# A change to a kernel

A Trainium2 kernel in raw Bass. Each change is traced through the code before it is run; then its result is given, and at the end why.

## The inputs

From the reference program:

~~~python
kernel_name = 'mk_cond_resid_d4_seqx_r8_238b59'
~~~

The reference program's inputs, by name, type and shape:

~~~text
x: float32 [8, 128, 512]
itok_B_0_7: int32 [8]
itok_B_2_6: int32 [8]
itok_B_0_15: int32 [8]
itok_Bx16_0_63: int32 [8, 16]
itok_B_207_1644: int32 [8]
L0_cond_W: float32 [512, 512]
L0_cond_Wr: float32 [8, 512]
L0_cond_A: float32 [8, 16, 512]
L0_cond_B: float32 [8, 512, 16]
L1_cond_W_gate: float32 [1376, 512]
L1_cond_W_up: float32 [1376, 512]
L1_cond_W_down: float32 [512, 1376]
L1_cond_A_gate: float32 [1, 16, 16, 512]
L1_cond_B_gate: float32 [1, 16, 1376, 16]
L1_cond_A_up: float32 [1, 16, 16, 512]
L1_cond_B_up: float32 [1, 16, 1376, 16]
L1_cond_A_down: float32 [1, 16, 16, 1376]
L1_cond_B_down: float32 [1, 16, 512, 16]
L2_cond_weight: float32 [16, 512, 512]
L3_cond_Wq: float32 [4096, 512]
L3_cond_Wk: float32 [1024, 512]
L3_cond_Wv: float32 [1024, 512]
L3_cond_Wo: float32 [512, 4096]
L3_cond_q_norm_w: float32 [128]
L3_cond_k_norm_w: float32 [128]
L3_cond_k_cache: float32 [64, 32, 8, 128]
L3_cond_v_cache: float32 [64, 32, 8, 128]
~~~

## The kernel

This version passes the check below. Parts that the changes do not touch are left out, as marked.

~~~python
import math
from contextlib import ExitStack
import concourse.bass as bass
from concourse import mybir
ALU = mybir.AluOpType
ACT = mybir.ActivationFunctionType
AX = mybir.AxisListType
F32 = mybir.dt.float32
F32R = mybir.dt.float32r
F16 = mybir.dt.float16
BF16 = mybir.dt.bfloat16
I32 = mybir.dt.int32
P = 128
NB, T, D = 8, 128, 512
NT = NB * T
HALF = NT // 2
KD = D // P
E, R = 8, 16
F = 1376
FT = -(-F // P)
FP = FT * P
HK, REP, DH = 8, 4, 128
PAGE, NPAGE = 32, 16
CACHED = PAGE * NPAGE
KEYS = CACHED + T
KT = KEYS // P
HB = 2
BLOCKS = HK // HB
STEPS = BLOCKS * NB
GROUPS = STEPS * HB
SCALE = 1.0 / math.sqrt(DH)
EPS = 1e-6
TWO_PI = 2 * math.pi
PI_A = 6.28125
PI_B = 0.0019350051879882812
PI_C = TWO_PI - PI_A - PI_B
ROUND = 12582912.0
NEG = -1e30
def build(nc, a, out, x3_dram, turn_dram):
    ds = bass.ds
    base = 16512
    KB = 1024
# ... lines 43 to 45 left out
        def take(self, name, shape, dt=F32):
            size = 2 if dt in (F16, BF16) else 4
            for n in shape[1:]:
                size *= n
            t = nc.alloc_sbuf_tensor_at(name, shape, dt, offset=self.at)
            self.at += -(-size // 32) * 32
            assert self.at <= self.end, name
            return t
    at = [base]
    def region(size):
        at[0] += size
        return at[0] - size
    r_xa, r_xb, r_acc, r_rope, r_kv = (region(16 * KB) for _ in range(5))
    r_w = region(80 * KB)
    r_arena = region(38 * KB + 512)
# ... lines 61 to 67 left out
    kc = [kv.take(f"kc{i}", [P, NPAGE, HB, PAGE]) for i in range(2)]
    vc = [kv.take(f"vc{i}", [P, CACHED // P, HB * DH]) for i in (1, 0)][::-1]
    w3 = Region(r_w, 80 * KB)
    W3 = {"wq": (KD, HB * REP * DH), "wkv": (KD, 2 * HB * DH), "wo": (HB * REP, D)}
    w3_at, set_size = {}, 0
    for name, (rows, cols) in W3.items():
        w3_at[name] = set_size
        set_size += rows * cols
    w3_all = w3.take("w3_all", [P, 2, set_size])
    r_w1 = r_w + 4 * set_size
    def w3_set(name, which):
        rows, cols = W3[name]
        one = w3_all[:, which, w3_at[name]:w3_at[name] + rows * cols]
        if len(one.shape) == 3:
            one = one.rearrange("p o n -> p (o n)")
        return one.rearrange("p (k n) -> p k n", n=cols)
    small = Region(r_small, nc.sbuf_usable_end - r_small)
    ident = small.take("ident", [P, P])
    iota = small.take("iota", [P, CACHED], F16)
# ... lines 87 to 104 left out
    q_raw = small.take("q_raw", [P, REP, DH])
    ar = Region(r_arena, 38 * KB + 512)
    prob = [ar.take(f"prob{i}", [P, REP, KEYS]) for i in range(2)]
    o_t = [ar.take(f"o_t{i}", [P, REP, T]) for i in range(2)]
    q_t = [ar.take(f"q_t{i}", [P, REP, T]) for i in range(2)]
    k_new = [ar.take(f"k_new{i}", [P, HB, T]) for i in range(2)]
    x_now = [ar.take(f"x_now{i}", [P, KD, T]) for i in range(2)]
    k_rot = ar.take("k_rot", [P, HB, DH])
    junk = ar.take("junk", [P, 2, DH], BF16)
    part_sk = ar.take("part_sk", [P, HB, DH])
    ov = Region(r_xa, 16 * KB)
    pt_h, pt_l = ([ov.take(f"pt_{n}{i}", [P, REP * T], F32R) for i in range(2)] for n in "hl")
    part_c = ov.take("part_c", [P, REP, DH])
    part_s = ov.take("part_s", [P, REP, DH])
    q_rot = ov.take("q_rot", [P, REP, DH])
    ov = Region(r_rope, 16 * KB)
    turn = [ov.take(f"turn{i}", [P, 4, DH]) for i in range(2)]
    q_h, q_l = ([ov.take(f"q_{n}{i}", [P, REP, T], F32R) for i in range(2)] for n in "hl")
    vn_h, vn_l = ([ov.take(f"vn_{n}{i}", [P, HB, DH], F32R) for i in range(2)] for n in "hl")
    ov = Region(r_xb, 16 * KB)
# ... lines 125 to 140 left out
        z.take(n, [P, NB, E]) for n in ("logit", "cand", "one1", "one2", "less", "gates", "lang"))
    top1, top2, pick, gap, e_gap, g1, g2 = (
        z.take(n, [P, NB]) for n in ("top1", "top2", "pick", "gap", "e_gap", "g1", "g2"))
# ... lines 144 to 159 left out
          Region(r_arena + 16 * KB, 8 * KB).take("w2_1", [P, KD, D])]
    y = Region(r_arena + 24 * KB, 4 * KB)
    x_sum = [y.take(f"x_sum{i}", [P, KD, T]) for i in range(2)]
    with ExitStack() as ctx:
        ps = ctx.enter_context(nc.psum_tensor("ps", [P, 8, 512], F32))
        s_ps = ps[:, 0:4, :].rearrange("p (s b) n -> p s (b n)", s=2)
        PT, OB, PJ = (4, 5), 6, 7
        def sem(name):
            return ctx.enter_context(nc.semaphore(name))
# ... lines 169 to 171 left out
        gu_loaded = [sem(f"gu_loaded{i}") for i in range(2)]
        down_loaded = [sem(f"down_loaded{i}") for i in range(2)]
        w2_loaded = [sem(f"w2_loaded{i}") for i in range(2)]
        w3_loaded = sem("w3_loaded")
        k_loaded, v_loaded = ([sem(f"{n}_loaded{i}") for i in range(2)] for n in "kv")
        stored, passed = sem("stored"), sem("passed")
        pool_step, dve_step, act_step = sem("pool_step"), sem("dve_step"), sem("act_step")
# ... lines 179 to 188 left out
            sem("l2_out"), sem("x3_summed"), sem("x3_turned"), sem("acc_ready"))
        mask_ready = sem("mask_ready")
        tables_stored = sem("tables_stored")
        x3_stored, step_loaded = ([sem(f"{n}{i}") for i in range(2)] for n in ("x3_stored", "step_loaded"))
        kc_high, kc_low, vc_high, vc_low = sem("kc_high"), sem("kc_low"), sem("vc_high"), sem("vc_low")
        vn_high, vn_low, q_low = sem("vn_high"), sem("vn_low"), sem("q_low")
        kv_projected, q_projected = sem("kv_projected"), sem("q_projected")
# ... lines 196 to 201 left out
        pt_full, pt_high, pt_low, pv_done = sem("pt_full"), sem("pt_high"), sem("pt_low"), sem("pv_done")
        o_taken, out_projected, out_added = sem("o_taken"), sem("out_projected"), sem("out_added")
        def wait(eng, s, v):
            if not (isinstance(v, int) and v <= 0):
                eng.wait_ge(s, v)
        def settle(eng, n):
            if not isinstance(n, int):
                eng.sem_inc(passed)
        def over_steps(eng, step):
            step(0, 0, False)
            step(1, 1, False)
            with eng.Fori(1, STEPS // 2 - 1) as c:
                step(2 * c, 0, False)
                step(2 * c + 1, 1, False)
            step(STEPS - 2, 0, False)
            step(STEPS - 1, 1, True)
        def over_hidden(eng, tile):
            tile(0, 0)
            tile(1, 1)
            with eng.Fori(1, FT // 2) as c:
                tile(2 * c, 0)
                tile(2 * c + 1, 1)
            tile(FT - 1, 0)
        def over_batches(eng, batch):
            batch(0, 0)
            batch(1, 1)
            with eng.Fori(1, NB // 2) as c:
                batch(2 * c, 0)
                batch(2 * c + 1, 1)
        def more(n, ahead):
            return not isinstance(n, int) or n + ahead < STEPS
        def key_tile(t):
            return (t - 1) % KT
        block = ctx.enter_context(nc.Block())
        @block.sync
        def _(sp):
# ... lines 238 to 253 left out
            def load_gu(f, par):
                wait(sp, up_done, 2 * f - 2)
                sp.dma_start(w_gu[par][:], a["w_gu"][ds(f, 1)].rearrange("o p g k n -> (o p) g k n")
                             ).then_inc(gu_loaded[par], 16)
            def load_w3(k):
                for name in W3:
                    sp.dma_start(w3_set(name, k % 2), a[name][k]).then_inc(w3_loaded, 16)
            load_gu(0, 0)
            load_gu(1, 1)
            load_w3(0)
            with sp.Fori(1, FT // 2) as c:
                load_gu(2 * c, 0)
                load_gu(2 * c + 1, 1)
            load_gu(FT - 1, 0)
            def load_w2(b, par):
                wait(sp, l2_out, b - 1)
                row = sp.value_load(ids[0:1, ds(NB + b, 1)], min_val=0, max_val=15)
                sp.dma_start(w2[par][:], a["w2"][ds(row, 1)].rearrange("o p k n -> (o p) k n")
                             ).then_inc(w2_loaded[par], 16)
# ... lines 273 to 301 left out
                load_w2(2 * c, 0)
                load_w2(2 * c + 1, 1)
            sp.wait_ge(l1_out, 2 * KD)
            sp.wait_ge(tables_stored, 64)
            sp.wait_ge(x3_stored[0], 16 * NB // 2)
            def load_step(m, par):
                wait(sp, q_projected, 2 * m - 2)
                settle(sp, m)
                wait(sp, q_roped, 2 * m - 2)
                settle(sp, m)
                b, k = m % NB, m // NB
                sp.dma_start(x_now[par][:], x3_dram[ds(b, 1)].rearrange("o p k t -> (o p) k t")).then_inc(step_loaded[par], 16)
                sp.dma_start(turn[par][:], turn_dram[ds(b, 1)].rearrange("o p f d -> (o p) f d")).then_inc(step_loaded[par], 16)
                if not (isinstance(m, int) and m < 1):
                    load_keys(m, par)
                    load_values(m, par)
            load_step(0, 0)
            sp.wait_ge(x3_stored[1], 16 * NB // 2)
            load_step(1, 1)
            for k in range(1, BLOCKS):
                sp.wait_ge(w3_loaded, 48 * k)
                wait(sp, out_projected, 16 * (k - 1))
                load_w3(k)
                with sp.Fori(4 * (k - 1) + 1, 4 * k + 1 if k < BLOCKS - 1 else STEPS // 2) as c:
                    load_step(2 * c, 0)
                    load_step(2 * c + 1, 1)
            sp.wait_ge(out_added, GROUPS)
            sp.dma_start(out, acc[:]).then_inc(stored, 16)
            sp.wait_ge(stored, 16)
        @block.gpsimd
        def _(pool):
# ... lines 333 to 381 left out
                pool.tensor_scalar(rs_q[:, s], ms[:], -1.0, 1.0, ALU.mult, ALU.mult).then_inc(rstd_ready, 1)
            def sine_q(m, par, s):
                pool.wait_ge(q_raw_ready, 2 * m + s + 1)
                wait(pool, q_roped, 2 * m + s)
                settle(pool, m)
                pool.tensor_tensor(part_s[:], q_raw[:], turn[par][:, 1:2, :].to_broadcast([P, REP, DH]), ALU.mult
                                   ).then_inc(q_sine, 1)
# ... lines 389 to 393 left out
            def low_k(m, par, s):
                pool.wait_ge(kc_high, 2 * m + s + 1)
                wait(pool, scored, 8 * m + 4 * s - 4)
                pool.tensor_tensor(k_l[s][:], kc[par][:, :, s, :], k_h[s][:].bitcast(F32), ALU.subtract).then_inc(kc_low, 1)
            def low_v(m, par, s):
                pool.wait_ge(vc_high, 2 * m + s + 1)
                wait(pool, pv_done, KT * (2 * m + s - 1))
                pool.tensor_tensor(v_l[s][:], vc[par][:, :, s * DH:(s + 1) * DH], v_h[s][:].bitcast(F32), ALU.subtract
                                   ).then_inc(vc_low, 1)
            low_k(0, 0, 0)
            low_k(0, 0, 1)
            rstd_k(0)
            sine_q(0, 0, 0)
# ... lines 407 to 424 left out
                if k:
                    rstd_q(k[0], k[2])
                scale_probs(j, s, 2)
            def step(n, par, last):
                m, j = n + 1, 2 * n + 1
                half(j, 1, (n, par, 1), (m, 1 - par, 0) if not last else None)
                half(j + 1, 0, (m, 1 - par, 0) if not last else None, (m, 1 - par, 1) if not last else None)
            over_steps(pool, step)
        @block.tensor
        def _(pe):
# ... lines 435 to 519 left out
            def turn_x(b, par):
                pe.wait_ge(x3_summed, b + 1)
                wait(pe, acc_ready, b - 1)
                for k in range(KD):
                    mm = pe.transpose(ps[:, 6 + par, k * P:(k + 1) * P], x_sum[par][:, k], ident[:])
                mm.then_inc(x3_turned, 1)
            def layer2(b, par):
                adapter(b, par)
                turn_x(b, par)
            over_batches(pe, layer2)
            pe.wait_ge(acc_ready, NB)
            def project_kv(m, par):
                blk = m // NB
                pe.wait_ge(w3_loaded, 48 * (blk + 1))
                pe.wait_ge(step_loaded[par], 32 * (m // 2 + 1))
                wait(pe, q_taken, 2 * m)
                for k in range(KD):
                    mm = pe.matmul(ps[:, PJ], x_now[par][:, k], w_block("wkv", blk)[:, k, :], start=k == 0, stop=k == KD - 1)
                mm.then_inc(kv_projected, 1)
            def w_block(name, blk):
                return w3_set(name, ds(blk % 2, 1) if not isinstance(blk, int) else blk % 2)
            def project_q(m, par, s, k0, k1):
                if k0 == 0:
                    if s == 0 and isinstance(m, int) and m < 2:
                        pe.wait_ge(k_raw_ready, m + 1)
                        pe.wait_ge(vn_low, m + 1)
                    wait(pe, out_added, 2 * m - 2 + s)
                    if m_is_first(m) and s == 1:
                        pe.wait_ge(k_taken, 1)
                for k in range(k0, k1):
                    mm = pe.matmul(ps[:, PJ], x_now[par][:, k],
                                   w_block("wq", m // NB)[:, k, s * REP * DH:(s + 1) * REP * DH],
                                   start=k == 0, stop=k == KD - 1)
                if k1 == KD:
                    mm.then_inc(q_projected, 1)
            def m_is_first(m):
                return isinstance(m, int) and m == 0
# ... lines 557 to 562 left out
            def turn_q(m, s):
                pe.wait_ge(q_raw_ready, 2 * m + s + 1)
                pe.wait_ge(q_roped, 2 * m + s + 1)
                for h in range(REP):
                    mm = pe.transpose(ps[:, PJ, h * T:(h + 1) * T], q_rot[:, h], ident[:])
                mm.then_inc(q_turned, 1)
# ... lines 569 to 602 left out
                pe.matmul(ps[:, OB], vl, pt_h[x][:], start=False, stop=False)
                pe.wait_ge(pt_low, KT * i + t + 1)
                pe.matmul(ps[:, OB], vh, pt_l[x][:], start=False, stop=t == KT - 1).then_inc(pv_done, 1)
            def project_out(i, blk, s, *before):
                pe.wait_ge(o_taken, i + 1)
                for semaphore, value in before:
                    pe.wait_ge(semaphore, value)
                for h in range(REP):
                    mm = pe.matmul(ps[:, PJ], o_t[s][:, h], w_block("wo", blk)[:, s * REP + h, :],
                                   start=h == 0, stop=h == REP - 1)
                mm.then_inc(out_projected, 1)
            project_kv(0, 0)
            project_q(0, 0, 0, 0, KD)
            turn_q(0, 0)
            turn_k(0)
            project_q(0, 0, 1, 0, KD)
            turn_q(0, 1)
            project_kv(1, 1)
            for h in range(REP):
# ... lines 622 to 648 left out
                if scores:
                    score(*scores, 3)
                weigh(i, n, par, s, 4)
            def step(n, par, last):
                i, m = 2 * n, n + 1
                first = isinstance(n, int) and n == 0
                if more(n, 1):
                    kv_read = ((k_raw_ready, n + 2), (vn_low, n + 2))
                    k_read_out = ((k_taken, n + 2),)
                else:
                    kv_read = ((q_taken, 2 * n + 2),)
                    k_read_out = ((out_added, 2 * n),)
                half(i, n, par, 0, (i + 1, n, par, 1), (m, 1 - par, 0) if not last else None,
                     (i - 1, (n - 1) // NB, 1) + kv_read if not first else None)
                half(i + 1, n, par, 1, (i + 2, m, 1 - par, 0) if not last else None,
                     (m, 1 - par, 1) if not last else None, (i, n // NB, 0) + k_read_out)
                if more(n, 2):
                    project_kv(n + 2, par)
            over_steps(pe, step)
            project_out(GROUPS - 1, BLOCKS - 1, 1, (out_added, GROUPS - 1))
        @block.scalar
        def _(act_e):
            for i in range(2):
# ... lines 672 to 685 left out
                    wait(act_e, act_ready, u - 1)
                    act_e.activation(sil[hf][:], ps[:, hf], ACT.Exp, scale=-1.0).then_inc(exp_g, 1)
            over_hidden(act_e, exp_gate)
            def keep_x(b, par):
                act_e.wait_ge(x3_summed, b + 1)
                act_e.dma_start(x3_dram[ds(b, 1)].rearrange("o p k t -> (o p) k t"), x_sum[par][:]).then_inc(x3_stored[par], 16)
                act_e.wait_ge(x3_turned, b + 1)
                act_e.copy(acc[:, ds(b, 1), :].rearrange("p o n -> p (o n)"), ps[:, 6 + par]).then_inc(acc_ready, 1)
            over_batches(act_e, keep_x)
            def square(done, src, heads, dst):
                for h in range(heads):
                    wait(act_e, squared, done + h - 1)
# ... lines 698 to 710 left out
            def square_q(m, s):
                act_e.wait_ge(q_raw_ready, 2 * m + s + 1)
                square(10 * m + 2 + 4 * s, q_raw, REP, ss_q[:, s])
            def take_k(m, par):
                act_e.wait_ge(k_turned, m + 1)
                wait(act_e, scored, 8 * m - 8)
                act_e.copy(k_new[par][:], ps[:, PJ, 0:HB * T]).then_inc(k_taken, 1)
            def take_q(m, s):
                act_e.wait_ge(q_turned, 2 * m + s + 1)
                wait(act_e, scored, 8 * m + 4 * s - 4)
                act_e.copy(q_h[s][:], ps[:, PJ])
                act_e.copy(q_t[s][:], ps[:, PJ]).then_inc(q_taken, 1)
            def exp_scores(j, s, h):
                act_e.wait_ge(masked, 4 * j + h + 1)
                if h == 0:
                    wait(act_e, pt_full, KT * (j - 1))
                act_e.activation(prob[s][:, h], s_ps[:, h % 2, 0:KEYS], ACT.Exp, bias=negmax[:, s, h:h + 1], scale=-1.0,
                                 accum_out=den[:, s, h:h + 1]).then_inc(exp_done, 1)
            def high_probs(i, s, t):
                act_e.wait_ge(pt_full, KT * i + t + 1)
                wait(act_e, pv_done, KT * i + t - 1)
                act_e.copy(pt_h[(s + t) % 2][:], ps[:, PT[(s + t) % 2]]).then_inc(pt_high, 1)
# ... lines 733 to 746 left out
            square_q(0, 0)
            take_q(0, 0)
            take_k(0, 0)
            take_raw_q(0, 1)
            square_q(0, 1)
            take_q(0, 1)
            high_v(0, 0, 0)
            take_kv(1, 1)
            for h in range(REP):
                exp_scores(0, 0, h)
            def half(i, s, v, k):
                if v:
                    exp_scores(i + 1, 1 - s, 0)
                    high_v(*v)
                if k:
                    high_k(*k)
                high_probs(i, s, 0)
                high_probs(i, s, 1)
                high_probs(i, s, 2)
                if k:
# ... lines 767 to 771 left out
                if k:
                    take_q(k[0], s)
                high_probs(i, s, 4)
                if v:
                    exp_scores(i + 1, 1 - s, 2)
                if k and s == 0:
                    take_k(k[0], k[1])
                if v:
                    exp_scores(i + 1, 1 - s, 3)
            def step(n, par, last):
                m = n + 1
                half(2 * n, 0, (n, par, 1), (m, 1 - par, 0) if not last else None)
                half(2 * n + 1, 1, (m, 1 - par, 0) if not last else None, (m, 1 - par, 1) if not last else None)
                if more(n, 2):
                    take_kv(n + 2, par)
            over_steps(act_e, step)
        @block.vector
        def _(dve):
# ... lines 790 to 892 left out
            def add_adapter(b, par):
                dve.wait_ge(l2_out, b + 1)
                wait(dve, x3_turned, b - 1)
                wait(dve, x3_stored[par], 16 * (b // 2))
                dve.tensor_tensor(x_sum[par][:], xa[:, :, ds(b * T, T)],
                                  ps[:, 4 + par].rearrange("p (k t) -> p k t", t=T), ALU.add).then_inc(x3_summed, 1)
            over_batches(dve, add_adapter)
            def set_mask(m, par):
                dve.tensor_scalar(mask[par][:, 0:CACHED], iota[:], len_f[:, ds(m % NB, 1)], NEG, ALU.is_ge, ALU.mult
                                  ).then_inc(mask_ready, 1)
# ... lines 903 to 908 left out
            def low_q(m, s):
                dve.wait_ge(q_taken, 2 * m + s + 1)
                wait(dve, scored, 8 * m + 4 * s - 4)
                dve.tensor_tensor(q_l[s][:], q_t[s][:], q_h[s][:].bitcast(F32), ALU.subtract).then_inc(q_low, 1)
            def rotate_k(m, par):
                dve.wait_ge(k_raw_ready, m + 1)
                dve.wait_ge(rstd_ready, 3 * m + 1)
                wait(dve, k_roped, m)
                wait(dve, k_turned, m)
                for h in range(HB):
                    for part, f in ((part_ck, 2), (part_sk, 3)):
                        last = dve.scalar_tensor_tensor(
                            out=part[:, h], in0=k_raw[:, h], scalar=rs_k[:, h:h + 1],
# ... lines 922 to 926 left out
            def cosine_q(m, par, s):
                dve.wait_ge(q_raw_ready, 2 * m + s + 1)
                wait(dve, q_roped, 2 * m + s)
                dve.tensor_tensor(part_c[:], q_raw[:], turn[par][:, 0:1, :].to_broadcast([P, REP, DH]), ALU.mult
                                  ).then_inc(q_cosine, 1)
            def sum_q(m, s):
                wait(dve, q_turned, 2 * m + s)
                dve.wait_ge(q_cosine, 2 * m + s + 1)
                dve.wait_ge(q_sine, 2 * m + s + 1)
                dve.tensor_tensor(q_rot[:, :, 0:64], part_c[:, :, 0:64], part_s[:, :, 64:128], ALU.add)
                dve.tensor_tensor(q_rot[:, :, 64:128], part_c[:, :, 64:128], part_s[:, :, 0:64], ALU.add).then_inc(q_roped, 1)
# ... lines 938 to 947 left out
            def invert_sum(j, s, h):
                dve.wait_ge(exp_done, 4 * j + h + 1)
                dve.reciprocal(rden[:, s, h:h + 1], den[:, s, h:h + 1]).then_inc(rden_ready, 1)
            def low_probs(i, s, t):
                dve.wait_ge(pt_high, KT * i + t + 1)
                wait(dve, pv_done, KT * i + t - 1)
                x = (s + t) % 2
                dve.tensor_tensor(pt_l[x][:], ps[:, PT[x]], pt_h[x][:].bitcast(F32), ALU.subtract).then_inc(pt_low, 1)
            def take_o(i, s):
                dve.wait_ge(pv_done, KT * (i + 1))
                wait(dve, out_projected, i - 1)
                dve.tensor_copy(o_t[s][:], ps[:, OB]).then_inc(o_taken, 1)
            def add_out(i, b):
                dve.wait_ge(out_projected, i + 1)
                wait(dve, out_added, i)
                to = acc[:, ds(b, 1), :].rearrange("p o n -> p (o n)")
                dve.tensor_tensor(to, ps[:, PJ], to, ALU.add).then_inc(out_added, 1)
# ... lines 965 to 970 left out
            sum_q(0, 0)
            rotate_k(0, 0)
            low_q(0, 0)
            cosine_q(0, 0, 1)
            sum_q(0, 1)
            low_q(0, 1)
            for h in range(REP):
                mask_scores(0, 0, 0, 0, h)
                if h > 0:
                    invert_sum(0, 0, h - 1)
            def half(i, s, scores, queries, out_rows):
                if queries and s == 0:
                    low_vn(queries[0], queries[1])
                if scores:
# ... lines 985 to 989 left out
                    add_out(*out_rows)
                low_probs(i, s, 0)
                low_probs(i, s, 1)
                if queries and s == 0:
                    set_mask(queries[0], queries[1])
                    rotate_k(queries[0], queries[1])
                low_probs(i, s, 2)
# ... lines 997 to 1007 left out
                if queries:
                    low_q(queries[0], s)
                low_probs(i, s, 4)
                if scores:
                    invert_sum(i + 1, 1 - s, 2)
                    mask_scores(*scores, 3)
                take_o(i, s)
            def step(n, par, last):
                i, m = 2 * n, n + 1
                first = isinstance(n, int) and n == 0
                half(i, 0, (i + 1, n, par, 1), (m, 1 - par, 0) if not last else None,
                     (i - 1, (n - 1) % NB) if not first else None)
                half(i + 1, 1, (i + 2, m, 1 - par, 0) if not last else None,
                     (m, 1 - par, 1) if not last else None, (i, n % NB))
            over_steps(dve, step)
            add_out(GROUPS - 1, NB - 1)
def kernel(**inputs):
# ... lines 1025 to 1066 left out
    for name, v in arrays.items():
        v = np.ascontiguousarray(v)
        feed[f"in_{name}"] = v
        aps[name] = nc.dram_tensor(f"in_{name}", v.shape, mybir.dt.from_np(v.dtype), kind="ExternalInput").ap()
    o = nc.dram_tensor("result", (NB, T, D), F32, kind="ExternalOutput").ap()
    x3 = nc.dram_tensor("x3_scratch", (NB, P, KD, T), F32, kind="Internal").ap()
    turn = nc.dram_tensor("turn_scratch", (NB, P, 4, DH), F32, kind="Internal").ap()
    build(nc, aps, o.rearrange("b t n -> t b n"), x3, turn)
    r = run_bass_kernel_spmd(nc, [feed], core_ids=[0])
    return r.results[0]["result"]
~~~

## The check

Each version is built for the chip and then run in the instruction-level simulator with its race detector on. The run must end, and the outputs must be finite and agree with the reference within bounds. A version can fail by a data race, a semaphore race, a deadlock, NaN or inf, wrong values, a read of memory that it has not written, or a refusal by the build. The simulator fills memory that was never written with NaN and refuses most reads of bytes that still belong to an earlier tile.

## Change 1, to the kernel above

~~~diff
--- before.py
+++ after.py
@@ -68,19 +68,13 @@
     kc = [kv.take(f"kc{i}", [P, NPAGE, HB, PAGE]) for i in range(2)]
     vc = [kv.take(f"vc{i}", [P, CACHED // P, HB * DH]) for i in (1, 0)][::-1]
     w3 = Region(r_w, 80 * KB)
-    W3 = {"wq": (KD, HB * REP * DH), "wkv": (KD, 2 * HB * DH), "wo": (HB * REP, D)}
-    w3_at, set_size = {}, 0
-    for name, (rows, cols) in W3.items():
-        w3_at[name] = set_size
-        set_size += rows * cols
-    w3_all = w3.take("w3_all", [P, 2, set_size])
-    r_w1 = r_w + 4 * set_size
-    def w3_set(name, which):
-        rows, cols = W3[name]
-        one = w3_all[:, which, w3_at[name]:w3_at[name] + rows * cols]
-        if len(one.shape) == 3:
-            one = one.rearrange("p o n -> p (o n)")
-        return one.rearrange("p (k n) -> p k n", n=cols)
+    W_KV, W_Q, W_O = 0, (1, 2), (3, 4)
+    w_h, w_l, w_raw = [], [], []
+    for u in range(5):
+        w_h.append(w3.take(f"w_h{u}", [P, KD, 4 * DH], F32R))
+        w_raw.append(Region(w3.at, 8 * KB).take(f"w_raw{u}", [P, KD, 4 * DH]))
+        w_l.append(w3.take(f"w_l{u}", [P, KD, 4 * DH], F32R))
+    r_w1 = r_w + 40 * KB
     small = Region(r_small, nc.sbuf_usable_end - r_small)
     ident = small.take("ident", [P, P])
     iota = small.take("iota", [P, CACHED], F16)
@@ -105,18 +99,19 @@
     q_raw = small.take("q_raw", [P, REP, DH])
     ar = Region(r_arena, 38 * KB + 512)
     prob = [ar.take(f"prob{i}", [P, REP, KEYS]) for i in range(2)]
-    o_t = [ar.take(f"o_t{i}", [P, REP, T]) for i in range(2)]
+    o_h, o_l = (ar.take(f"o_{n}", [P, REP, T], F32R) for n in "hl")
     q_t = [ar.take(f"q_t{i}", [P, REP, T]) for i in range(2)]
     k_new = [ar.take(f"k_new{i}", [P, HB, T]) for i in range(2)]
-    x_now = [ar.take(f"x_now{i}", [P, KD, T]) for i in range(2)]
-    k_rot = ar.take("k_rot", [P, HB, DH])
+    x_hl = [ar.take(f"x_hl{i}", [P, 2, KD, T], F32R) for i in range(2)]
+    x_h, x_l = ([x_hl[i][:, n] for i in range(2)] for n in range(2))
     junk = ar.take("junk", [P, 2, DH], BF16)
-    part_sk = ar.take("part_sk", [P, HB, DH])
     ov = Region(r_xa, 16 * KB)
     pt_h, pt_l = ([ov.take(f"pt_{n}{i}", [P, REP * T], F32R) for i in range(2)] for n in "hl")
     part_c = ov.take("part_c", [P, REP, DH])
     part_s = ov.take("part_s", [P, REP, DH])
     q_rot = ov.take("q_rot", [P, REP, DH])
+    k_rot = ov.take("k_rot", [P, HB, DH])
+    part_sk = ov.take("part_sk", [P, HB, DH])
     ov = Region(r_rope, 16 * KB)
     turn = [ov.take(f"turn{i}", [P, 4, DH]) for i in range(2)]
     q_h, q_l = ([ov.take(f"q_{n}{i}", [P, REP, T], F32R) for i in range(2)] for n in "hl")
@@ -160,6 +155,8 @@
           Region(r_arena + 16 * KB, 8 * KB).take("w2_1", [P, KD, D])]
     y = Region(r_arena + 24 * KB, 4 * KB)
     x_sum = [y.take(f"x_sum{i}", [P, KD, T]) for i in range(2)]
+    y = Region(r_arena + 28 * KB, 8 * KB)
+    x_split = [y.take(f"x_split{i}", [P, 2, KD, T], F32R) for i in range(2)]
     with ExitStack() as ctx:
         ps = ctx.enter_context(nc.psum_tensor("ps", [P, 8, 512], F32))
         s_ps = ps[:, 0:4, :].rearrange("p (s b) n -> p s (b n)", s=2)
@@ -172,7 +169,8 @@
         gu_loaded = [sem(f"gu_loaded{i}") for i in range(2)]
         down_loaded = [sem(f"down_loaded{i}") for i in range(2)]
         w2_loaded = [sem(f"w2_loaded{i}") for i in range(2)]
-        w3_loaded = sem("w3_loaded")
+        w_loaded, w_high, w_low = ([sem(f"w_{n}{u}") for u in range(5)] for n in ("loaded", "high", "low"))
+        x3_high, x3_low, o_high = sem("x3_high"), sem("x3_low"), sem("o_high")
         k_loaded, v_loaded = ([sem(f"{n}_loaded{i}") for i in range(2)] for n in "kv")
         stored, passed = sem("stored"), sem("passed")
         pool_step, dve_step, act_step = sem("pool_step"), sem("dve_step"), sem("act_step")
@@ -189,7 +187,7 @@
             sem("l2_out"), sem("x3_summed"), sem("x3_turned"), sem("acc_ready"))
         mask_ready = sem("mask_ready")
         tables_stored = sem("tables_stored")
-        x3_stored, step_loaded = ([sem(f"{n}{i}") for i in range(2)] for n in ("x3_stored", "step_loaded"))
+        x3_stored, x3_loaded, turn_loaded = ([sem(f"{n}{i}") for i in range(2)] for n in ("x3_stored", "x3_loaded", "turn_loaded"))
         kc_high, kc_low, vc_high, vc_low = sem("kc_high"), sem("kc_low"), sem("vc_high"), sem("vc_low")
         vn_high, vn_low, q_low = sem("vn_high"), sem("vn_low"), sem("q_low")
         kv_projected, q_projected = sem("kv_projected"), sem("q_projected")
@@ -208,13 +206,19 @@
             if not isinstance(n, int):
                 eng.sem_inc(passed)
         def over_steps(eng, step):
-            step(0, 0, False)
-            step(1, 1, False)
-            with eng.Fori(1, STEPS // 2 - 1) as c:
-                step(2 * c, 0, False)
-                step(2 * c + 1, 1, False)
-            step(STEPS - 2, 0, False)
-            step(STEPS - 1, 1, True)
+            step(0, 0, 0, 0)
+            step(1, 1, 1, 0)
+            with eng.Fori(1, NB // 2 - 1) as c:
+                step(2 * c, 0, None, 0)
+                step(2 * c + 1, 1, None, 0)
+            with eng.Fori(1, BLOCKS) as k:
+                for phase in range(-2, 2):
+                    step(NB * k + phase, phase % 2, phase, k)
+                with eng.Fori(1, NB // 2 - 1) as c:
+                    step(NB * k + 2 * c, 0, None, k)
+                    step(NB * k + 2 * c + 1, 1, None, k)
+            step(STEPS - 2, 0, None, BLOCKS)
+            step(STEPS - 1, 1, None, BLOCKS)
         def over_hidden(eng, tile):
             tile(0, 0)
             tile(1, 1)
@@ -230,6 +234,11 @@
                 batch(2 * c + 1, 1)
         def more(n, ahead):
             return not isinstance(n, int) or n + ahead < STEPS
+        def splits(phase, k):
+            early1 = [(W_KV, k)] if phase == -2 else []
+            late0 = {-1: [(W_Q[1], k)], 0: [(W_O[0], k)]}.get(phase, [])
+            late1 = {-2: [(W_Q[0], k)], 0: [(W_O[1], k)]}.get(phase, [])
+            return early1, late0, late1
         def key_tile(t):
             return (t - 1) % KT
         block = ctx.enter_context(nc.Block())
@@ -255,12 +264,23 @@
                 wait(sp, up_done, 2 * f - 2)
                 sp.dma_start(w_gu[par][:], a["w_gu"][ds(f, 1)].rearrange("o p g k n -> (o p) g k n")
                              ).then_inc(gu_loaded[par], 16)
-            def load_w3(k):
-                for name in W3:
-                    sp.dma_start(w3_set(name, k % 2), a[name][k]).then_inc(w3_loaded, 16)
+            def load_weights(u, k):
+                used, value = {W_KV: (kv_projected, NB * k), W_Q[0]: (q_projected, 2 * NB * k - 1),
+                               W_Q[1]: (q_projected, 2 * NB * k), W_O[0]: (out_projected, 2 * NB * k - 1),
+                               W_O[1]: (out_projected, 2 * NB * k)}[u]
+                wait(sp, used, value)
+                settle(sp, k)
+                if u == W_KV:
+                    src = a["wkv"][ds(k, 1)]
+                elif u in W_Q:
+                    src = a["wq"][ds(k, 1)][:, :, :, (u - W_Q[0]) * REP * DH:(u - W_Q[0] + 1) * REP * DH]
+                else:
+                    src = a["wo"][ds(k, 1)][:, :, (u - W_O[0]) * REP:(u - W_O[0] + 1) * REP]
+                sp.dma_start(w_raw[u][:], src.rearrange("o p k n -> (o p) k n")).then_inc(w_loaded[u], 16)
             load_gu(0, 0)
             load_gu(1, 1)
-            load_w3(0)
+            load_weights(W_KV, 0)
+            load_weights(W_Q[0], 0)
             with sp.Fori(1, FT // 2) as c:
                 load_gu(2 * c, 0)
                 load_gu(2 * c + 1, 1)
@@ -302,29 +322,36 @@
                 load_w2(2 * c, 0)
                 load_w2(2 * c + 1, 1)
             sp.wait_ge(l1_out, 2 * KD)
+            load_weights(W_Q[1], 0)
             sp.wait_ge(tables_stored, 64)
-            sp.wait_ge(x3_stored[0], 16 * NB // 2)
-            def load_step(m, par):
-                wait(sp, q_projected, 2 * m - 2)
-                settle(sp, m)
+            def load_step(m, par, middle=(), end=()):
                 wait(sp, q_roped, 2 * m - 2)
                 settle(sp, m)
-                b, k = m % NB, m // NB
-                sp.dma_start(x_now[par][:], x3_dram[ds(b, 1)].rearrange("o p k t -> (o p) k t")).then_inc(step_loaded[par], 16)
-                sp.dma_start(turn[par][:], turn_dram[ds(b, 1)].rearrange("o p f d -> (o p) f d")).then_inc(step_loaded[par], 16)
+                b = m % NB
+                sp.dma_start(turn[par][:], turn_dram[ds(b, 1)].rearrange("o p f d -> (o p) f d")).then_inc(turn_loaded[par], 16)
                 if not (isinstance(m, int) and m < 1):
                     load_keys(m, par)
+                for u, k in middle:
+                    load_weights(u, k)
+                if not (isinstance(m, int) and m < 1):
                     load_values(m, par)
+                for u, k in end:
+                    load_weights(u, k)
             load_step(0, 0)
-            sp.wait_ge(x3_stored[1], 16 * NB // 2)
+            load_weights(W_O[0], 0)
+            load_weights(W_O[1], 0)
             load_step(1, 1)
-            for k in range(1, BLOCKS):
-                sp.wait_ge(w3_loaded, 48 * k)
-                wait(sp, out_projected, 16 * (k - 1))
-                load_w3(k)
-                with sp.Fori(4 * (k - 1) + 1, 4 * k + 1 if k < BLOCKS - 1 else STEPS // 2) as c:
-                    load_step(2 * c, 0)
-                    load_step(2 * c + 1, 1)
+            with sp.Fori(1, NB // 2) as c:
+                load_step(2 * c, 0)
+                load_step(2 * c + 1, 1)
+            with sp.Fori(1, BLOCKS) as k:
+                load_step(NB * k, 0, [(W_KV, k)], [(W_Q[0], k)])
+                load_step(NB * k + 1, 1, [(W_Q[1], k)])
+                load_step(NB * k + 2, 0, [(W_O[0], k)], [(W_O[1], k)])
+                load_step(NB * k + 3, 1)
+                with sp.Fori(2, NB // 2) as c:
+                    load_step(NB * k + 2 * c, 0)
+                    load_step(NB * k + 2 * c + 1, 1)
             sp.wait_ge(out_added, GROUPS)
             sp.dma_start(out, acc[:]).then_inc(stored, 16)
             sp.wait_ge(stored, 16)
@@ -382,6 +409,8 @@
                 pool.tensor_scalar(rs_q[:, s], ms[:], -1.0, 1.0, ALU.mult, ALU.mult).then_inc(rstd_ready, 1)
             def sine_q(m, par, s):
                 pool.wait_ge(q_raw_ready, 2 * m + s + 1)
+                if s == 0:
+                    pool.wait_ge(turn_loaded[par], 16 * (m // 2 + 1))
                 wait(pool, q_roped, 2 * m + s)
                 settle(pool, m)
                 pool.tensor_tensor(part_s[:], q_raw[:], turn[par][:, 1:2, :].to_broadcast([P, REP, DH]), ALU.mult
@@ -400,6 +429,15 @@
                 wait(pool, pv_done, KT * (2 * m + s - 1))
                 pool.tensor_tensor(v_l[s][:], vc[par][:, :, s * DH:(s + 1) * DH], v_h[s][:].bitcast(F32), ALU.subtract
                                    ).then_inc(vc_low, 1)
+            def load_tokens(m, par):
+                wait(pool, q_projected, 2 * m - 2)
+                settle(pool, m)
+                pool.dma_start(x_hl[par][:], x3_dram[ds(m % NB, 1)].rearrange("o p h k t -> (o p) h k t")
+                               ).then_inc(x3_loaded[par], 16)
+            pool.wait_ge(x3_stored[0], 16 * NB // 2)
+            load_tokens(0, 0)
+            pool.wait_ge(x3_stored[1], 16 * NB // 2)
+            load_tokens(1, 1)
             low_k(0, 0, 0)
             low_k(0, 0, 1)
             rstd_k(0)
@@ -425,8 +463,11 @@
                 if k:
                     rstd_q(k[0], k[2])
                 scale_probs(j, s, 2)
-            def step(n, par, last):
+            def step(n, par, phase, k):
+                last = not more(n, 1)
                 m, j = n + 1, 2 * n + 1
+                if more(n, 2):
+                    load_tokens(n + 2, par)
                 half(j, 1, (n, par, 1), (m, 1 - par, 0) if not last else None)
                 half(j + 1, 0, (m, 1 - par, 0) if not last else None, (m, 1 - par, 1) if not last else None)
             over_steps(pool, step)
@@ -525,31 +566,39 @@
                 mm.then_inc(x3_turned, 1)
             def layer2(b, par):
                 adapter(b, par)
-                turn_x(b, par)
+                if not (isinstance(b, int) and b == 0):
+                    turn_x(b - 1, 1 - par)
             over_batches(pe, layer2)
+            turn_x(NB - 1, 1)
             pe.wait_ge(acc_ready, NB)
-            def project_kv(m, par):
-                blk = m // NB
-                pe.wait_ge(w3_loaded, 48 * (blk + 1))
-                pe.wait_ge(step_loaded[par], 32 * (m // 2 + 1))
+            def split_products(to, pairs):
+                for n, (xh, xl, wh, wl) in enumerate(pairs[0]):
+                    pe.matmul(to, xh, wh, start=pairs[1] and n == 0, stop=False)
+                    pe.matmul(to, xh, wl, start=False, stop=False)
+                    mm = pe.matmul(to, xl, wh, start=False, stop=pairs[2] and n == len(pairs[0]) - 1)
+                return mm
+            def project_kv(m, par, new=None):
+                if new is not None:
+                    pe.wait_ge(w_low[W_KV], new + 1)
+                pe.wait_ge(x3_loaded[par], 16 * (m // 2 + 1))
                 wait(pe, q_taken, 2 * m)
-                for k in range(KD):
-                    mm = pe.matmul(ps[:, PJ], x_now[par][:, k], w_block("wkv", blk)[:, k, :], start=k == 0, stop=k == KD - 1)
+                u = W_KV
+                mm = split_products(ps[:, PJ], ([(x_h[par][:, k], x_l[par][:, k], w_h[u][:, k], w_l[u][:, k])
+                                                 for k in range(KD)], True, True))
                 mm.then_inc(kv_projected, 1)
-            def w_block(name, blk):
-                return w3_set(name, ds(blk % 2, 1) if not isinstance(blk, int) else blk % 2)
-            def project_q(m, par, s, k0, k1):
+            def project_q(m, par, s, new, k0, k1):
+                u = W_Q[s]
                 if k0 == 0:
+                    if new is not None:
+                        pe.wait_ge(w_low[u], new + 1)
                     if s == 0 and isinstance(m, int) and m < 2:
                         pe.wait_ge(k_raw_ready, m + 1)
                         pe.wait_ge(vn_low, m + 1)
                     wait(pe, out_added, 2 * m - 2 + s)
                     if m_is_first(m) and s == 1:
                         pe.wait_ge(k_taken, 1)
-                for k in range(k0, k1):
-                    mm = pe.matmul(ps[:, PJ], x_now[par][:, k],
-                                   w_block("wq", m // NB)[:, k, s * REP * DH:(s + 1) * REP * DH],
-                                   start=k == 0, stop=k == KD - 1)
+                mm = split_products(ps[:, PJ], ([(x_h[par][:, k], x_l[par][:, k], w_h[u][:, k], w_l[u][:, k])
+                                                 for k in range(k0, k1)], k0 == 0, k1 == KD))
                 if k1 == KD:
                     mm.then_inc(q_projected, 1)
             def m_is_first(m):
@@ -603,19 +652,21 @@
                 pe.matmul(ps[:, OB], vl, pt_h[x][:], start=False, stop=False)
                 pe.wait_ge(pt_low, KT * i + t + 1)
                 pe.matmul(ps[:, OB], vh, pt_l[x][:], start=False, stop=t == KT - 1).then_inc(pv_done, 1)
-            def project_out(i, blk, s, *before):
+            def project_out(i, s, new, *before):
+                u = W_O[s]
+                if new is not None:
+                    pe.wait_ge(w_low[u], new + 1)
                 pe.wait_ge(o_taken, i + 1)
                 for semaphore, value in before:
                     pe.wait_ge(semaphore, value)
-                for h in range(REP):
-                    mm = pe.matmul(ps[:, PJ], o_t[s][:, h], w_block("wo", blk)[:, s * REP + h, :],
-                                   start=h == 0, stop=h == REP - 1)
+                mm = split_products(ps[:, PJ], ([(o_h[:, h], o_l[:, h], w_h[u][:, h], w_l[u][:, h])
+                                                 for h in range(REP)], True, True))
                 mm.then_inc(out_projected, 1)
-            project_kv(0, 0)
-            project_q(0, 0, 0, 0, KD)
+            project_kv(0, 0, 0)
+            project_q(0, 0, 0, 0, 0, KD)
             turn_q(0, 0)
             turn_k(0)
-            project_q(0, 0, 1, 0, KD)
+            project_q(0, 0, 1, 0, 0, KD)
             turn_q(0, 1)
             project_kv(1, 1)
             for h in range(REP):
@@ -649,7 +700,8 @@
                 if scores:
                     score(*scores, 3)
                 weigh(i, n, par, s, 4)
-            def step(n, par, last):
+            def step(n, par, phase, k):
+                last = not more(n, 1)
                 i, m = 2 * n, n + 1
                 first = isinstance(n, int) and n == 0
                 if more(n, 1):
@@ -658,14 +710,16 @@
                 else:
                     kv_read = ((q_taken, 2 * n + 2),)
                     k_read_out = ((out_added, 2 * n),)
-                half(i, n, par, 0, (i + 1, n, par, 1), (m, 1 - par, 0) if not last else None,
-                     (i - 1, (n - 1) // NB, 1) + kv_read if not first else None)
+                new_q, new_kv = (k if phase == p else None for p in (-1, -2))
+                new_o = [k if phase == p else None for p in (0, 1)]
+                half(i, n, par, 0, (i + 1, n, par, 1), (m, 1 - par, 0, new_q) if not last else None,
+                     (i - 1, 1, new_o[1]) + kv_read if not first else None)
                 half(i + 1, n, par, 1, (i + 2, m, 1 - par, 0) if not last else None,
-                     (m, 1 - par, 1) if not last else None, (i, n // NB, 0) + k_read_out)
+                     (m, 1 - par, 1, new_q) if not last else None, (i, 0, new_o[0]) + k_read_out)
                 if more(n, 2):
-                    project_kv(n + 2, par)
+                    project_kv(n + 2, par, new_kv)
             over_steps(pe, step)
-            project_out(GROUPS - 1, BLOCKS - 1, 1, (out_added, GROUPS - 1))
+            project_out(GROUPS - 1, 1, None, (out_added, GROUPS - 1))
         @block.scalar
         def _(act_e):
             for i in range(2):
@@ -686,11 +740,19 @@
                     wait(act_e, act_ready, u - 1)
                     act_e.activation(sil[hf][:], ps[:, hf], ACT.Exp, scale=-1.0).then_inc(exp_g, 1)
             over_hidden(act_e, exp_gate)
+            def split_weights(u, k):
+                act_e.wait_ge(w_loaded[u], 16 * (k + 1))
+                act_e.copy(w_h[u][:], w_raw[u][:]).then_inc(w_high[u], 1)
             def keep_x(b, par):
                 act_e.wait_ge(x3_summed, b + 1)
-                act_e.dma_start(x3_dram[ds(b, 1)].rearrange("o p k t -> (o p) k t"), x_sum[par][:]).then_inc(x3_stored[par], 16)
+                wait(act_e, x3_stored[par], 16 * (b // 2))
+                act_e.copy(x_split[par][:, 0], x_sum[par][:]).then_inc(x3_high, 1)
+                act_e.wait_ge(x3_low, b + 1)
+                act_e.dma_start(x3_dram[ds(b, 1)].rearrange("o p h k t -> (o p) h k t"), x_split[par][:].bitcast(F32)).then_inc(x3_stored[par], 16)
                 act_e.wait_ge(x3_turned, b + 1)
                 act_e.copy(acc[:, ds(b, 1), :].rearrange("p o n -> p (o n)"), ps[:, 6 + par]).then_inc(acc_ready, 1)
+            split_weights(W_KV, 0)
+            split_weights(W_Q[0], 0)
             over_batches(act_e, keep_x)
             def square(done, src, heads, dst):
                 for h in range(heads):
@@ -747,6 +809,7 @@
             square_q(0, 0)
             take_q(0, 0)
             take_k(0, 0)
+            split_weights(W_Q[1], 0)
             take_raw_q(0, 1)
             square_q(0, 1)
             take_q(0, 1)
@@ -754,12 +817,18 @@
             take_kv(1, 1)
             for h in range(REP):
                 exp_scores(0, 0, h)
-            def half(i, s, v, k):
+            def high_o(i):
+                act_e.wait_ge(pv_done, KT * (i + 1))
+                wait(act_e, out_projected, i)
+                act_e.copy(o_h[:].rearrange("p h t -> p (h t)"), ps[:, OB]).then_inc(o_high, 1)
+            def half(i, s, v, k, early=(), late=()):
                 if v:
                     exp_scores(i + 1, 1 - s, 0)
                     high_v(*v)
                 if k:
                     high_k(*k)
+                for u, blk in early:
+                    split_weights(u, blk)
                 high_probs(i, s, 0)
                 high_probs(i, s, 1)
                 high_probs(i, s, 2)
@@ -772,16 +841,22 @@
                 if k:
                     take_q(k[0], s)
                 high_probs(i, s, 4)
+                for u, blk in late:
+                    split_weights(u, blk)
                 if v:
                     exp_scores(i + 1, 1 - s, 2)
                 if k and s == 0:
                     take_k(k[0], k[1])
+                high_o(i)
                 if v:
                     exp_scores(i + 1, 1 - s, 3)
-            def step(n, par, last):
+            def step(n, par, phase, k):
+                last = not more(n, 1)
                 m = n + 1
-                half(2 * n, 0, (n, par, 1), (m, 1 - par, 0) if not last else None)
-                half(2 * n + 1, 1, (m, 1 - par, 0) if not last else None, (m, 1 - par, 1) if not last else None)
+                early1, late0, late1 = splits(phase, k)
+                half(2 * n, 0, (n, par, 1), (m, 1 - par, 0) if not last else None, (), late0)
+                half(2 * n + 1, 1, (m, 1 - par, 0) if not last else None, (m, 1 - par, 1) if not last else None,
+                     early1, late1)
                 if more(n, 2):
                     take_kv(n + 2, par)
             over_steps(act_e, step)
@@ -893,9 +968,17 @@
             def add_adapter(b, par):
                 dve.wait_ge(l2_out, b + 1)
                 wait(dve, x3_turned, b - 1)
-                wait(dve, x3_stored[par], 16 * (b // 2))
+                wait(dve, x3_high, b - 1)
                 dve.tensor_tensor(x_sum[par][:], xa[:, :, ds(b * T, T)],
                                   ps[:, 4 + par].rearrange("p (k t) -> p k t", t=T), ALU.add).then_inc(x3_summed, 1)
+                dve.wait_ge(x3_high, b + 1)
+                dve.tensor_tensor(x_split[par][:, 1], x_sum[par][:], x_split[par][:, 0].bitcast(F32), ALU.subtract
+                                  ).then_inc(x3_low, 1)
+            def split_weights(u, k):
+                dve.wait_ge(w_high[u], k + 1)
+                dve.tensor_tensor(w_l[u][:], w_raw[u][:], w_h[u][:].bitcast(F32), ALU.subtract).then_inc(w_low[u], 1)
+            split_weights(W_KV, 0)
+            split_weights(W_Q[0], 0)
             over_batches(dve, add_adapter)
             def set_mask(m, par):
                 dve.tensor_scalar(mask[par][:, 0:CACHED], iota[:], len_f[:, ds(m % NB, 1)], NEG, ALU.is_ge, ALU.mult
@@ -915,6 +998,7 @@
                 dve.wait_ge(rstd_ready, 3 * m + 1)
                 wait(dve, k_roped, m)
                 wait(dve, k_turned, m)
+                dve.wait_ge(turn_loaded[par], 16 * (m // 2 + 1))
                 for h in range(HB):
                     for part, f in ((part_ck, 2), (part_sk, 3)):
                         last = dve.scalar_tensor_tensor(
@@ -927,6 +1011,8 @@
             def cosine_q(m, par, s):
                 dve.wait_ge(q_raw_ready, 2 * m + s + 1)
                 wait(dve, q_roped, 2 * m + s)
+                if s == 0:
+                    dve.wait_ge(turn_loaded[par], 16 * (m // 2 + 1))
                 dve.tensor_tensor(part_c[:], q_raw[:], turn[par][:, 0:1, :].to_broadcast([P, REP, DH]), ALU.mult
                                   ).then_inc(q_cosine, 1)
             def sum_q(m, s):
@@ -953,10 +1039,11 @@
                 wait(dve, pv_done, KT * i + t - 1)
                 x = (s + t) % 2
                 dve.tensor_tensor(pt_l[x][:], ps[:, PT[x]], pt_h[x][:].bitcast(F32), ALU.subtract).then_inc(pt_low, 1)
-            def take_o(i, s):
-                dve.wait_ge(pv_done, KT * (i + 1))
-                wait(dve, out_projected, i - 1)
-                dve.tensor_copy(o_t[s][:], ps[:, OB]).then_inc(o_taken, 1)
+            def low_o(i):
+                dve.wait_ge(o_high, i + 1)
+                wait(dve, out_projected, i)
+                dve.tensor_tensor(o_l[:].rearrange("p h t -> p (h t)"), ps[:, OB],
+                                  o_h[:].rearrange("p h t -> p (h t)").bitcast(F32), ALU.subtract).then_inc(o_taken, 1)
             def add_out(i, b):
                 dve.wait_ge(out_projected, i + 1)
                 wait(dve, out_added, i)
@@ -971,6 +1058,7 @@
             sum_q(0, 0)
             rotate_k(0, 0)
             low_q(0, 0)
+            split_weights(W_Q[1], 0)
             cosine_q(0, 0, 1)
             sum_q(0, 1)
             low_q(0, 1)
@@ -978,7 +1066,7 @@
                 mask_scores(0, 0, 0, 0, h)
                 if h > 0:
                     invert_sum(0, 0, h - 1)
-            def half(i, s, scores, queries, out_rows):
+            def half(i, s, scores, queries, out_rows, early=(), late=()):
                 if queries and s == 0:
                     low_vn(queries[0], queries[1])
                 if scores:
@@ -990,6 +1078,8 @@
                     add_out(*out_rows)
                 low_probs(i, s, 0)
                 low_probs(i, s, 1)
+                for u, blk in early:
+                    split_weights(u, blk)
                 if queries and s == 0:
                     set_mask(queries[0], queries[1])
                     rotate_k(queries[0], queries[1])
@@ -1008,17 +1098,21 @@
                 if queries:
                     low_q(queries[0], s)
                 low_probs(i, s, 4)
+                for u, blk in late:
+                    split_weights(u, blk)
                 if scores:
                     invert_sum(i + 1, 1 - s, 2)
                     mask_scores(*scores, 3)
-                take_o(i, s)
-            def step(n, par, last):
+                low_o(i)
+            def step(n, par, phase, k):
+                last = not more(n, 1)
                 i, m = 2 * n, n + 1
                 first = isinstance(n, int) and n == 0
+                early1, late0, late1 = splits(phase, k)
                 half(i, 0, (i + 1, n, par, 1), (m, 1 - par, 0) if not last else None,
-                     (i - 1, (n - 1) % NB) if not first else None)
+                     (i - 1, (n - 1) % NB) if not first else None, (), late0)
                 half(i + 1, 1, (i + 2, m, 1 - par, 0) if not last else None,
-                     (m, 1 - par, 1) if not last else None, (i, n % NB))
+                     (m, 1 - par, 1) if not last else None, (i, n % NB), early1, late1)
             over_steps(dve, step)
             add_out(GROUPS - 1, NB - 1)
 def kernel(**inputs):
@@ -1069,7 +1163,7 @@
         feed[f"in_{name}"] = v
         aps[name] = nc.dram_tensor(f"in_{name}", v.shape, mybir.dt.from_np(v.dtype), kind="ExternalInput").ap()
     o = nc.dram_tensor("result", (NB, T, D), F32, kind="ExternalOutput").ap()
-    x3 = nc.dram_tensor("x3_scratch", (NB, P, KD, T), F32, kind="Internal").ap()
+    x3 = nc.dram_tensor("x3_scratch", (NB, P, 2, KD, T), F32, kind="Internal").ap()
     turn = nc.dram_tensor("turn_scratch", (NB, P, 4, DH), F32, kind="Internal").ap()
     build(nc, aps, o.rearrange("b t n -> t b n"), x3, turn)
     r = run_bass_kernel_spmd(nc, [feed], core_ids=[0])
~~~

### Trace

1. The diff, in order.
- Weights: `w3_all` becomes five units `w_h`/`w_l` (F32R), with `w_raw` on the bytes of `w_l`. `r_w1` is now `r_w + 40 * KB`.
- Arena: `o_t` becomes `o_h`, `o_l`; `x_now` becomes `x_hl`; `k_rot` and `part_sk` move to `r_xa`. `x_split` is new at `r_arena + 28 * KB`.
- Semaphores: `w_loaded`/`w_high`/`w_low` (5 each), `x3_high`, `x3_low`, `o_high`, `x3_loaded`, `turn_loaded`.
- `over_steps` gets phases and nested loops, and `splits` is new.
- sync: `load_weights` is new, `load_step` is rewritten, and both `x3_stored` waits go.
- gpsimd: `load_tokens` with the two `x3_stored` waits.
- tensor: `turn_x` comes one batch later, and `split_products` uses bank 7.
- scalar and vector: splits of weights, of x3 and of the output (bank 6).
- The DRAM scratch doubles to `(NB, P, 2, KD, T)`.

2. Weight bytes. One tile is 4 * 512 * 4 = 8192 bytes, so five units of 16 KB fill the 80 KB region exactly. The old set was 4096 + 2048 + 4096 = 10240 words, or 40 KB, so `r_w1` keeps its place. `w_raw[u]` and `w_l[u]` share an address. The subtraction reads and writes the same element positions, after `w_high` shows that ScalarE has finished reading.

3. `r_xa`: four pt tiles take 8 KB, and `part_c`, `part_s` and `q_rot` take 6 KB. `k_rot` and `part_sk` take 1 KB each, for a total of 16384 bytes, exactly the region.

4. Arena in bytes:
- prob: 2 * 10240 = 20480.
- `o_h`, `o_l`: to 24576.
- `q_t`: to 28672.
- `k_new`: 2 * 1024, to 30720.
- `x_hl[0]`: 30720 to 34816. `x_hl[1]`: 34816 to 38912.
- junk: to 39424, which is 38 * 1024 + 512. It fits with nothing over.

5. Loop cover with NB = 8, BLOCKS = 4. Steps 0 and 1 come first, then 2 to 5. For k = 1 they are 6, 7, 8, 9 and then 10 to 13; k = 3 ends at 29, and 30 and 31 follow. No step is missed. `par = phase % 2` gives 0, 1, 0, 1 for phases -2 to 1, which matches the step parity.

6. Is a weight unit overwritten while TensorE still reads it? For k = 1, W_KV waits for `kv_projected` 8, W_Q[0] for `q_projected` 15, and W_Q[1] for 16. W_O[0] waits for `out_projected` 15 and W_O[1] for 16. Each value is the last old use of its unit. ScalarE's write of `w_h` waits for `w_loaded`, so it follows too.

7. Can the weight loads deadlock? W_KV for k = 1 is needed by `project_kv(8)` at the end of step 6, and is split in the second half of step 6 after a load gated by step 5. W_Q[0] needs `project_q(7, s=0)` from the first half of step 6; it is split late in the second half and used in step 7. W_Q[1] is split in the first half of step 7 and used in its second half. W_O[0] is split in the first half of step 8 and used in the second. W_O[1] is split there and used in step 9. No cycle shows; the waits inside `load_keys` and `load_values` are left out.

8. F32R by DMA: the scratch is F32 and `x_hl` is F32R, so `load_tokens` is a casting DMA. The Trainium skill's DMA page says that a float32r destination always casts, and that casting belongs to GpSimd's queue. `pool.dma_start` satisfies this. The store bitcasts to F32, so it needs no cast.

9. x3 split, batch b. ScalarE waits for `x3_stored[par]` at 16 * (b // 2), writes the high half and increments `x3_high`. VectorE waits for `x3_high` b + 1 and writes the low half. ScalarE waits for `x3_low` b + 1 and then stores. Reuse of `x_sum[par]` after TensorE's and ScalarE's reads is held by `x3_turned` b - 1 and `x3_high` b - 1, both reached by batch b - 2. For these reads the same-parity reuse closes.

10. `turn_x(b - 1)` now follows `adapter(b)`. `add_adapter(b)` needs `x3_turned` b - 1, which `turn_x(b - 2)` in layer2(b - 1) gives. The batch-7 transpose follows the loop. The waits inside `adapter` are left out, so nothing is concluded there.

11. Output split: `high_o(i)` waits for `pv_done` 5(i + 1) and `out_projected` i, so the single `o_h` is free. `low_o` waits for `o_high` i + 1, which keeps the two engines apart on bank 6. `project_out` waits for `o_taken` i + 1.

12. Removed waits on sync: the W_Q[1], W_O[0] and W_O[1] loads can now start before layer 2 ends. They write `r_w` + 40 KB and up. What layer 2 keeps there, if anything, is on left-out lines, so this stays open and carries no verdict.

13. Does the first `load_tokens` hit live x3 tiles? `x_split` has two tiles of 2 * 4 * 128 * 4 = 4096 bytes. `x_split[0]` is 28672 to 32768 and `x_split[1]` is 32768 to 36864. `x_hl[0]` is 30720 to 34816. It overlaps `x_split[0]` at 30720 to 32768 and also `x_split[1]` at 32768 to 34816.

14. What guards that write? gpsimd runs `pool.wait_ge(x3_stored[0], 16 * NB // 2)`, which is 64, and then `load_tokens(0, 0)`. The value 64 covers the stores of batches 0, 2, 4 and 6, all from `x_split[0]`. Inside `load_tokens(0, 0)` the `q_projected` wait has value -2 and is skipped. The wait on `x3_stored[1]` for 64 comes only afterwards, before `load_tokens(1, 1)`.

15. Batch 7 has parity 1. Its high half, low half and store DMA all use `x_split[1]`, and its completion is `x3_stored[1]` going from 48 to 64. Nothing printed makes the batch-6 store wait for it. Even with the batch-7 tile already written, its store may still be reading 32768 to 34816 while the gpsimd DMA writes those bytes. The Trainium skill's DMA page says that nothing orders DMAs across the engines and that the ordering available is the completion semaphore, so the two queues give no order.

16. Could an earlier gpsimd wait cover it? Lines 333 to 381 are partly left out. `acc_ready` 8 would not suffice, because `keep_x` issues the store and never waits for the batch-7 completion. Only `x3_stored[1]` at 64 shows that the read is over, and the printed wait for it stands after the load. The second load, 34816 to 38912, is behind both waits and is clean.

17. Weighing: the space sums, semaphore counts and weight rotation close. The definite fault is the gpsimd load into `x_hl[0]`, unordered with the batch-7 accesses of `x_split[1]` over 2048 bytes per partition. The pair is unordered on every schedule, and it comes before the attention steps. Possible overlap of the early weight loads with layer-2 buffers would be the same kind of fault. The forecast is a data race.

Verdict before the run: it fails with a data race (chance of passing: 6 in 100).

### Result

The version failed with a data race.

~~~text
RaceCondition: Single-core race (core 0)
WRITE(x_hl0_105) without proper synchronization with prior op READ(x_split1_189) which is DVE instruction #178, but this WRITE is only synchronized with DVE instructions through #176. The current op is SDMA packets on SWDGE queue 0 (qPoolDynamic) engines 0,1,2,3,4,5,6,7,8,9,10,11,12,13,14,15 (#5 on engine 0).
Prior Instruction I-14474 : DVE TensorTensor wait:S[x3_high]>=R[DVE_tmp_14461] out=[dt.float32r@x_split1_189_set+512:[[1024, 128], [1, 512]]] in=[dt.float32@x_sum1_187_set:[[512, 128], [1, 512]], dt.float32@x_split1_189_set:[[1024, 128], [1, 512]]] op=AluOpType.subtract  update:S[x3_low]++1
Current Instruction I-6059 :  PL DMACopy wait:S[x3_stored0]>=64 out=[dt.float32r@x_hl0_105_set:[[1024, 128], [1, 1024]]] in=[dt.float32@x3_scratch_set:[[1024, 128], [1, 1024]]] queue=qPoolDynamic mode=Copy oob_is_err=True cce_op=AluOpType.bypass single_packet=False ant_dge_precooked=False  update:S[x3_loaded0]+=16
~~~

## Trying a fix

Steps 13 to 16 found it. `x_hl0_105` is `x_hl[0]`, loaded behind only `x3_stored0` >= 64; `x_split1_189` is `x_split[1]`, still read by DVE #178's subtraction, while synchronization reaches #176. The first load must also follow `x3_stored[1]` at 64.

~~~diff
--- before.py
+++ after.py
@@ -436,6 +436,6 @@
                                ).then_inc(x3_loaded[par], 16)
             pool.wait_ge(x3_stored[0], 16 * NB // 2)
+            pool.wait_ge(x3_stored[1], 16 * NB // 2)
             load_tokens(0, 0)
-            pool.wait_ge(x3_stored[1], 16 * NB // 2)
             load_tokens(1, 1)
             low_k(0, 0, 0)
~~~

The batch-7 store follows `x3_low` 8, so `x3_stored[1]` at 64 covers both its own read and VectorE's accesses of `x_split[1]`. Neither store needs `x_hl`, so the moved wait closes no cycle, and no count or address changes. The remaining risk is a fault behind the first one, in the attention steps or in left-out lines: early weight loads over layer-2 buffers, the nested loops, or the moved `k_rot`. A pass is the likelier outcome. Chance of passing: 77 in 100.

The patched version passed the check.

The pass confirms that waiting for both `x3_stored` semaphores before `load_tokens(0, 0)` removes the reported race, and that no other fault shows in the simulator. It was not run on a chip. The patch cures the fault. It adds no order beyond what the shared bytes need, and gives up the overlap of the first token load with batch 7's split and store. Nothing else of the change is lost, and the printed code shows no second place to mend.

## Why change 1 failed

The rule is in the code and message: a write to bytes still to be read by another engine or queue needs a wait that covers the reader, and here the parity-0 count covers parity 1 only as far as the order in the code carries it: VectorE through #176, and not batch 7's split or store.

Before the change, `x_now[0]` lay at arena bytes 30720 to 32768, above both `x_sum` tiles, and `x_split` did not exist. As far as the printed tiles show, the even-parity wait had only the scratch data to guard.

A chip would be exposed too: DMA and VectorE are independent, so batch 7's scratch tokens could be corrupted. Not run.

The trace in hindsight. The forecast was right. Steps 13 to 15 decided it. The message names VectorE's read of the high half, where step 15 dwelt on the store's read; step 17's "batch-7 accesses" covers both.

Step 12's doubt rested on left-out lines. The patched version keeps those early weight loads and adds no wait on sync, so the simulator found no fault there. Steps 7 and 10 also left lines unseen; the pass shows no deadlock in the simulator.

To carry over. When a change lays a new temporary over a buffer that a later phase loads, compute both byte ranges. Then check that the waits ahead of each load cover the last use of every copy of the temporary whose bytes it touches, not only the one with the same index.
